# A change to a kernel

A Trainium2 kernel in Tile for eight cores. Each change is traced through the code before it is run; then its result is given, and at the end why.

## The inputs

From the reference program:

~~~python
kernel_name = 'mk_conv_attn_hybrid_d2_conv_nchw512_r4_565495'
~~~

The reference program's inputs, by name, type and shape, before any split over the cores:

~~~text
x: bfloat16 [8, 128, 16, 16]
L0_conv_wq: bfloat16 [64, 128]
L0_conv_bq: bfloat16 [64]
L0_conv_wk: bfloat16 [64, 128]
L0_conv_bk: bfloat16 [64]
L0_conv_wv: bfloat16 [128, 128]
L0_conv_wkm: bfloat16 [1, 128]
L0_conv_bkm: bfloat16 [1]
L0_conv_gamma: bfloat16 [1]
L1_attn_q_w: bfloat16 [128, 128]
L1_attn_q_b: bfloat16 [128]
L1_attn_k_w: bfloat16 [128, 128]
L1_attn_k_b: bfloat16 [128]
L1_attn_v_w: bfloat16 [128, 128]
L1_attn_v_b: bfloat16 [128]
L1_attn_out_w: bfloat16 [128, 128]
L1_attn_out_b: bfloat16 [128]
L1_ffn_router_w: bfloat16 [128, 8]
L1_ffn_w1: bfloat16 [8, 128, 256]
L1_ffn_w2: bfloat16 [8, 256, 128]
L1_ffn_w3: bfloat16 [8, 128, 256]
~~~

## The kernel

This version passes the check below.

~~~python
import math
from concourse import bass, mybir
from concourse.libnrt import (
    PhysicalAddress,
    get_dma_mask_from_physical,
    logical_to_physical_core_id,
)
BF = mybir.dt.bfloat16
F32 = mybir.dt.float32
ALU = mybir.AluOpType
ACT = mybir.ActivationFunctionType
AX = mybir.AxisListType
def input_shard_spec():
    return {}
def kernel(tc, ins, outs):
    nc = tc.nc
    out = outs[0]
    x = ins["x"].rearrange("b c h w -> c b (h w)")
    with (
        tc.tile_pool(name="const", bufs=1) as cp,
        tc.tile_pool(name="work", bufs=1) as wp,
        tc.tile_pool(name="psc", bufs=4, space=bass.MemoryType.PSUM) as pc,
        tc.tile_pool(name="psm", bufs=3, space=bass.MemoryType.PSUM) as pm,
        tc.tile_pool(name="psy", bufs=1, space=bass.MemoryType.PSUM) as py,
    ):
        def cbank(dt=F32):
            return pc.tile([128, 512 if dt == F32 else 1024], dt, tag="c", name="c")
        def mbank():
            return pm.tile([128, 512], F32, tag="m", name="m")
        def wt(shape, dt, name):
            return wp.tile(shape, dt, name=name)
        def load(eng, name, shape, src, dt=BF):
            t = cp.tile(shape, dt, name=name)
            eng.dma_start(out=t[:], in_=src)
            return t
        pid = nc.vector.partition_id()
        nc.scalar.preload_act_table_set("natural_log_exp_and_others")
        xh = [cp.tile([128, 4, 256], BF, name=f"xh{i}") for i in range(2)]
        wq = load(nc.sync, "wq", [64, 128], ins["L0_conv_wq"][:, :])
        wk = load(nc.scalar, "wk", [64, 128], ins["L0_conv_wk"][:, :])
        nc.gpsimd.dma_start(out=xh[0][:], in_=x[:, 0:4, :])
        nc.sync.dma_start(out=xh[1][:], in_=x[:, 4:8, :])
        bq = load(nc.scalar, "bq", [64, 1], ins["L0_conv_bq"].rearrange("(p o) -> p o", o=1))
        wkm = load(nc.scalar, "wkm", [128, 1], ins["L0_conv_wkm"].rearrange("o c -> c o"))
        wv = load(nc.sync, "wv", [128, 128], ins["L0_conv_wv"][:, :])
        gam = load(nc.sync, "gam", [128, 1], ins["L0_conv_gamma"][:].partition_broadcast(128))
        ident = cp.tile([128, 128], BF, name="ident")
        nc.vector.memset(ident[:], 1.0)
        nc.gpsimd.affine_select(out=ident[:], in_=ident[:], compare_op=ALU.is_equal, fill=0.0,
                                base=0, pattern=[[-1, 128]], channel_multiplier=1)
        aw, ab = {}, {}
        for n in ("q", "k", "v", "out"):
            aw[n] = load(nc.sync, f"{n}_w", [128, 128], ins[f"L1_attn_{n}_w"][:, :])
        for n in ("q", "k", "v"):
            ab[n] = load(nc.gpsimd, f"{n}_b", [128, 1], ins[f"L1_attn_{n}_b"].rearrange("(p o) -> p o", o=1))
        ob = load(nc.gpsimd, "out_b", [1, 128], ins["L1_attn_out_b"].rearrange("(o p) -> o p", o=1))
        rw = load(nc.gpsimd, "rw", [128, 8], ins["L1_ffn_router_w"][:, :])
        w1 = load(nc.sync, "w1", [128, 8, 256], ins["L1_ffn_w1"].rearrange("e d f -> d e f"))
        w3 = load(nc.sync, "w3", [128, 8, 256], ins["L1_ffn_w3"].rearrange("e d f -> d e f"))
        w2 = load(nc.sync, "w2", [128, 8, 2, 128], ins["L1_ffn_w2"].rearrange("e (p j) d -> p e j d", j=2))
        every = [cp.tile([128, 8, 128], BF, name=f"every{i}") for i in range(2)]
        for i in range(2):
            nc.vector.memset(every[i][:], 0.0)
        with tc.collective(replica_groups=[list(range(8))], shared_outs=[every[0][:], every[1][:]], sems=2) as cc:
            blk = cp.tile([128, 128], BF, name="blk")
            nc.vector.memset(blk[:], 1.0)
            b3 = blk[:].rearrange("p (h d) -> p h d", d=16)
            nc.gpsimd.affine_select(out=b3, in_=b3, compare_op=ALU.is_ge, fill=0.0, base=0,
                                    pattern=[[-16, 8], [0, 16]], channel_multiplier=1)
            nc.gpsimd.affine_select(out=b3, in_=b3, compare_op=ALU.is_ge, fill=0.0, base=15,
                                    pattern=[[16, 8], [0, 16]], channel_multiplier=-1)
            wd = cp.tile([128, 8, 128], BF, name="wd")
            for d in range(8):
                nc.gpsimd.tensor_scalar(wd[:, d, :], blk[:], math.cos(math.pi / 16 * d), 1.0, ALU.mult, ALU.mult)
            identh = cp.tile([128, 128], BF, name="identh")
            nc.gpsimd.tensor_scalar(identh[:], ident[:], 0.5, 1.0, ALU.mult, ALU.mult)
            identf = cp.tile([128, 128], F32, name="identf")
            nc.gpsimd.tensor_copy(identf[:], ident[:])
            ones = cp.tile([1, 128], BF, name="ones")
            nc.vector.memset(ones[:], 1.0)
            eps5 = cp.tile([128, 1], F32, name="eps5")
            nc.vector.memset(eps5[:], 1e-5)
            mhalf = cp.tile([128, 1], F32, name="mhalf")
            nc.vector.memset(mhalf[:], -0.5)
            kpad = cp.tile([128, 352], BF, name="kpad")
            vpad = cp.tile([128, 352], BF, name="vpad")
            nc.vector.memset(kpad[:, 0:96], 0.0)
            nc.vector.memset(vpad[:, 0:96], 0.0)
            mt_ps = cbank()
            nc.tensor.matmul(mt_ps[:, 0:128], lhsT=wq[:], rhs=wk[:], start=True, stop=True)
            nc.tensor.matmul(mt_ps[:, 128:129], lhsT=wk[:], rhs=bq[:], start=True, stop=True)
            mt = cp.tile([128, 128], BF, name="mt")
            nc.vector.tensor_scalar_mul(mt[:], mt_ps[:, 0:128], 0.125)
            u = cp.tile([128, 1], F32, name="u")
            nc.vector.scalar_tensor_tensor(u[:], mt_ps[:, 128:129], 0.125, wkm[:], ALU.mult, ALU.add)
            gamf = cp.tile([128, 1], F32, name="gamf")
            nc.vector.tensor_copy(gamf[:], gam[:])
            wvT = cp.tile([128, 128], BF, name="wvT")
            awT = cp.tile([128, 4, 128], BF, name="awT")
            abf = cp.tile([128, 3], F32, name="abf")
            rwf = cp.tile([128, 8], F32, name="rwf")
            def prep_wv():
                ps = cbank(BF)
                nc.tensor.transpose(ps[:, 0:128], wv[:], ident[:])
                nc.vector.tensor_scalar_mul(wvT[:], ps[:, 0:128], gamf[:])
            def prep_attn():
                ps = cbank(BF)
                for i, n in enumerate(("q", "k", "v", "out")):
                    nc.tensor.transpose(ps[:, i * 128:(i + 1) * 128], aw[n][:], ident[:])
                nc.scalar.copy(awT[:].rearrange("p a b -> p (a b)"), ps[:, 0:512])
                for i, n in enumerate(("q", "k", "v")):
                    nc.gpsimd.tensor_copy(abf[:, i:i + 1], ab[n][:])
                nc.gpsimd.tensor_copy(rwf[:], rw[:])
            def rstd_act(var, tag):
                ln = wt([128, 1], F32, f"ln{tag}")
                r = wt([128, 1], F32, f"rstd{tag}")
                nc.scalar.activation(ln[:], var, ACT.Ln, bias=eps5[:])
                nc.scalar.activation(r[:], ln[:], ACT.Exp, scale=-0.5)
                return r
            def rstd_pool(var, tag):
                ve = wt([128, 1], F32, f"ve{tag}")
                r = wt([128, 1], F32, f"rstd{tag}")
                nc.vector.tensor_scalar_add(ve[:], var, 1e-5)
                nc.gpsimd.tensor_tensor(r[:], ve[:], mhalf[:], ALU.pow)
                return r
            def stats(src, tag):
                st = wt([128, 6], F32, f"st{tag}")
                mv = wt([128, 2], F32, f"mv{tag}")
                nc.vector.bn_stats(st[:], src)
                nc.vector.bn_aggr(mv[:], st[:])
                return mv
            X1, X2, X2T, CMB = {}, {}, {}, {}
            def l0(h):
                xs = xh[h]
                xo = wt([128, 4, 32], BF, f"xo{h}")
                nc.vector.tensor_copy(xo[:], xs[:, :, bass.ds(pid * 32, 32)])
                xof = xo[:].rearrange("p b m -> p (b m)")
                g_ps = cbank()
                nc.tensor.matmul(g_ps[:, 0:128], lhsT=mt[:], rhs=xof, start=True, stop=True)
                g = wt([128, 128], BF, f"g{h}")
                nc.vector.tensor_scalar_add(g[:], g_ps[:, 0:128], u[:])
                sim = cbank()
                for j in range(4):
                    nc.tensor.matmul(sim[32 * j:32 * j + 32, 0:256], lhsT=g[:, j * 32:(j + 1) * 32], rhs=xs[:, j, :],
                                     start=True, stop=True)
                nmax = wt([128, 1], F32, f"nmax{h}")
                nc.vector.tensor_reduce(nmax[:], sim[:, 0:256], axis=AX.X, op=ALU.max, negate=True)
                P = wt([128, 256], BF, f"P{h}")
                ssum = wt([128, 1], F32, f"ssum{h}")
                nc.scalar.activation(P[:], sim[:, 0:256], ACT.Exp, bias=nmax[:], accum_out=ssum[:])
                rs = wt([128, 1], F32, f"rs{h}")
                nc.vector.reciprocal(rs[:], ssum[:])
                if h == 0:
                    prep_wv()
                vT = wt([128, 4, 2, 128], BF, f"vT{h}")
                for p in range(2):
                    v_ps = cbank()
                    for i in range(4):
                        j, hh = divmod(p * 4 + i, 2)
                        nc.tensor.matmul(v_ps[:, i * 128:(i + 1) * 128], lhsT=xs[:, j, hh * 128:(hh + 1) * 128],
                                         rhs=wvT[:], start=True, stop=True)
                    dst = vT[:, 2 * p:2 * p + 2, :, :].rearrange("p a h o -> p (a h o)")
                    if p:
                        nc.vector.tensor_copy(dst, v_ps[:])
                    else:
                        nc.scalar.copy(dst, v_ps[:])
                xT_ps = cbank(BF)
                nc.tensor.transpose(xT_ps[:, 0:128], xof, ident[:])
                xT = wt([128, 128], BF, f"xT{h}")
                nc.scalar.copy(xT[:], xT_ps[:, 0:128])
                pt_ps = cbank(BF)
                for i in range(2):
                    nc.tensor.transpose(pt_ps[:, i * 128:(i + 1) * 128], P[:, i * 128:(i + 1) * 128], ident[:])
                PT = wt([128, 2, 128], BF, f"PT{h}")
                nc.vector.tensor_copy(PT[:].rearrange("p a b -> p (a b)"), pt_ps[:, 0:256])
                av = cbank()
                for j in range(4):
                    for i in range(2):
                        nc.tensor.matmul(av[32 * j:32 * j + 32, 0:128], lhsT=PT[:, i, 32 * j:32 * j + 32],
                                         rhs=vT[:, j, i, :], start=(i == 0), stop=(i == 1))
                x1 = wt([128, 128], F32, f"x1{h}")
                nc.vector.scalar_tensor_tensor(x1[:], av[:, 0:128], rs[:], xT[:], ALU.mult, ALU.add)
                X1[h] = x1
            def attn(h):
                x1 = X1[h]
                mv = stats(x1[:], f"a{h}")
                r = rstd_act(mv[:, 1:2], f"a{h}")
                xn = wt([128, 128], BF, f"xn{h}")
                nc.vector.tensor_scalar(xn[:], x1[:], mv[:, 0:1], r[:], ALU.subtract, ALU.mult)
                t_ps = cbank(BF)
                nc.tensor.transpose(t_ps[:, 0:128], xn[:], ident[:])
                lT = wt([128, 128], BF, f"lT{h}")
                nc.vector.tensor_copy(lT[:], t_ps[:, 0:128])
                if h == 0:
                    prep_attn()
                o = 96 + 128 * h
                q = wt([128, 128], BF, f"q{h}")
                ps = cbank()
                for i in range(3):
                    nc.tensor.matmul(ps[:, i * 128:(i + 1) * 128], lhsT=awT[:, i, :], rhs=lT[:], start=True, stop=True)
                nc.vector.tensor_scalar(q[:], ps[:, 0:128], abf[:, 0:1], 0.0, ALU.add, ALU.max)
                nc.scalar.activation(kpad[:, o:o + 128], ps[:, 128:256], ACT.Relu, bias=abf[:, 1:2])
                nc.scalar.activation(vpad[:, o:o + 128], ps[:, 256:384], ACT.Identity, bias=abf[:, 2:3])
                nd = 4 if h == 0 else 8
                def win(t, r0, n):
                    a = t[:, 32 * r0:32 * r0 + 128]
                    return bass.AP(a.tensor, a.offset, [a.ap[0], [32, n], [1, 128]])
                prod = wt([128, nd, 128], BF, f"prod{h}")
                T = wt([128, nd, 128], BF, f"T{h}")
                qb = q[:].unsqueeze(1).to_broadcast([128, 4, 128])
                for r0 in range(0, nd, 4):
                    nc.vector.tensor_tensor(prod[:, r0:r0 + 4, :], qb, win(kpad, r0, 4), ALU.mult)
                small = cbank()
                for r in range(nd):
                    d = nd - 1 - r
                    nc.tensor.matmul(small[:, 0:8], lhsT=prod[:, r, :], rhs=wd[:, d, ::16], start=(r == 0), stop=(r == nd - 1))
                rd = wt([128, 8], F32, f"rd{h}")
                nc.vector.tensor_scalar_max(rd[:], small[:, 0:8], 1e-6)
                nc.vector.reciprocal(rd[:], rd[:])
                rx = wt([128, 128], F32, f"rx{h}")
                nc.gpsimd.tensor_copy(rx[:].rearrange("p (a b) -> p a b", b=16),
                                      rd[:].unsqueeze(2).to_broadcast([128, 8, 16]))
                rb_ps = cbank()
                nc.tensor.matmul(rb_ps[:, 0:128], lhsT=rx[:], rhs=identf[:],
                                 start=True, stop=True)
                rb = wt([128, 128], F32, f"rb{h}")
                nc.scalar.copy(rb[:], rb_ps[:, 0:128])
                for r0 in range(0, nd, 4):
                    s_ps = cbank()
                    for i in range(4):
                        nc.tensor.matmul(s_ps[:, i * 128:(i + 1) * 128], lhsT=wd[:, nd - 1 - r0 - i, :], rhs=prod[:, r0 + i, :],
                                         start=True, stop=True)
                    nc.vector.tensor_tensor(T[:, r0:r0 + 4, :], s_ps[:].rearrange("p (a b) -> p a b", b=128), win(vpad, r0, 4),
                                            ALU.mult)
                num = cbank()
                for r in range(nd):
                    nc.tensor.matmul(num[:, 0:128], lhsT=ident[:], rhs=T[:, r, :], start=(r == 0), stop=(r == nd - 1))
                att = wt([128, 128], BF, f"att{h}")
                nc.vector.tensor_tensor(att[:], num[:, 0:128], rb[:], ALU.mult)
                ao = cbank()
                nc.tensor.matmul(ao[:, 0:128], lhsT=ones[:], rhs=ob[:], start=True, stop=False)
                nc.tensor.matmul(ao[:, 0:128], lhsT=att[:], rhs=awT[:, 3, :], start=False, stop=True)
                x2 = wt([128, 128], F32, f"x2{h}")
                nc.vector.tensor_tensor(x2[:], ao[:, 0:128], x1[:], ALU.add)
                X2[h] = x2
            def router(h):
                x2 = X2[h]
                mv = stats(x2[:], f"b{h}")
                r = rstd_act(mv[:, 1:2], f"b{h}") if h == 0 else rstd_pool(mv[:, 1:2], f"b{h}")
                xn = wt([128, 128], F32, f"yn{h}")
                nc.vector.tensor_scalar(xn[:], x2[:], mv[:, 0:1], r[:], ALU.subtract, ALU.mult)
                t_ps = cbank()
                nc.tensor.transpose(t_ps[:, 0:128], xn[:], identf[:])
                x2T = wt([128, 128], BF, f"x2T{h}")
                nc.vector.tensor_copy(x2T[:], t_ps[:, 0:128])
                x2Tf = wt([128, 128], F32, f"x2Tf{h}")
                nc.vector.tensor_copy(x2Tf[:], t_ps[:, 0:128])
                X2T[h] = x2T
                lg = cbank()
                nc.tensor.matmul(lg[:, 0:8], lhsT=x2Tf[:], rhs=rwf[:], start=True, stop=True)
                m8 = wt([128, 8], F32, f"m8{h}")
                nc.vector.max(m8[:], lg[:, 0:8])
                nb = wt([128, 1], F32, f"nb{h}")
                nc.vector.tensor_scalar(nb[:], m8[:, 0:1], m8[:, 1:2], -0.5, ALU.add, ALU.mult)
                th = wt([128, 8], F32, f"th{h}")
                nc.scalar.activation(th[:], lg[:, 0:8], ACT.Tanh, bias=nb[:])
                mk = wt([128, 8], F32, f"mk{h}")
                nc.vector.tensor_scalar(mk[:], lg[:, 0:8], m8[:, 1:2], None, ALU.is_ge)
                cmb = wt([128, 8], BF, f"cmb{h}")
                nc.vector.scalar_tensor_tensor(cmb[:], th[:], 1.0, mk[:], ALU.add, ALU.mult)
                CMB[h] = cmb
            Y, XS, MINE = {}, {}, {}
            def combine(h, half):
                if half == 0:
                    XS[h] = wt([128, 8, 128], BF, f"xs{h}")
                cb = mbank()
                for i in range(4):
                    e = half * 4 + i
                    nc.tensor.matmul(cb[:, i * 128:(i + 1) * 128], lhsT=CMB[h][:, e:e + 1].to_broadcast([128, 128]),
                                     rhs=identh[:], start=True, stop=True)
                x2b = X2T[h][:].unsqueeze(1).to_broadcast([128, 4, 128])
                dst = XS[h][:, half * 4:half * 4 + 4, :]
                if half == 0:
                    nc.vector.tensor_tensor(dst, cb[:].rearrange("p (a b) -> p a b", b=128), x2b, ALU.mult)
                else:
                    cs = wt([128, 4, 128], BF, f"cs{h}")
                    nc.scalar.copy(cs[:].rearrange("p a b -> p (a b)"), cb[:])
                    nc.gpsimd.tensor_tensor(dst, cs[:], x2b, ALU.mult)
            def moe_pair(h, p):
                if p == 0:
                    Y[h] = py.tile([128, 512], F32, tag="y", name="y")
                y = Y[h]
                gp = mbank()
                for i in range(2):
                    for j in range(2):
                        nc.tensor.matmul(gp[:, (2 * i + j) * 128:(2 * i + j + 1) * 128], lhsT=w1[:, 2 * p + i, j::2],
                                         rhs=X2T[h][:], start=True, stop=True)
                sg = wt([128, 512], BF, f"sg{h}{p}")
                nc.scalar.activation(sg[:], gp[:], ACT.Silu)
                if p in (0, 1):
                    combine(h, p)
                up = mbank()
                for i in range(2):
                    for j in range(2):
                        nc.tensor.matmul(up[:, (2 * i + j) * 128:(2 * i + j + 1) * 128], lhsT=w3[:, 2 * p + i, j::2],
                                         rhs=XS[h][:, 2 * p + i, :], start=True, stop=True)
                hb = wt([128, 512], BF, f"hb{h}{p}")
                nc.vector.tensor_tensor(hb[:], up[:], sg[:], ALU.mult)
                if p == 0:
                    nc.tensor.matmul(y[:, 0:128], lhsT=X2[h][:], rhs=identf[:], start=True, stop=False)
                for i in range(2):
                    for j in range(2):
                        nc.tensor.matmul(y[:, 0:128], lhsT=w2[:, 2 * p + i, j, :],
                                         rhs=hb[:, (2 * i + j) * 128:(2 * i + j + 1) * 128],
                                         start=False, stop=(p == 3 and i == 1 and j == 1))
            def finish(h):
                MINE[h] = wt([128, 128], BF, f"mine{h}")
                nc.vector.tensor_copy(MINE[h][:], Y[h][:, 0:128])
            def gather(h):
                recv = cc.sems[h]
                for arm in tc.SwitchCoreId([mybir.EngineType.Pool]):
                    rank = arm.logical % 8
                    base = arm.logical - rank
                    def phys(r):
                        return logical_to_physical_core_id(base + r, arm.node_id_4)
                    if rank == 0:
                        cc.wait_entry_barrier(synchronizes=[every[h][:]])
                        n = sum(bin(get_dma_mask_from_physical(phys(r), phys(0))).count("1") for r in range(1, 8))
                        cc.wait_inc(recv, n, acquire=[every[h][:]])
                    else:
                        pa = PhysicalAddress.from_phys(phys(0), node_id=arm.node_id_4)
                        cc.remote_dma(every[h][:, rank, :], MINE[h][:], remote_sem=recv, pid=pa.pnc, routing_id=pa.rid,
                                      dma_engine_mask=get_dma_mask_from_physical(arm.pa.phys, pa.phys))
            od = out.rearrange("b c h w -> c b (h w)")
            def store(h, engs):
                fin = wt([128, 4, 256], BF, f"fin{h}")
                f4 = fin[:].rearrange("p b (r m) -> p b r m", r=8)
                nc.gpsimd.tensor_copy(f4[:, :, 0, :], MINE[h][:].rearrange("p (b m) -> p b m", b=4))
                ev = every[h][:].rearrange("p r (b m) -> p b r m", b=4)
                n = len(engs)
                for i, (ce, de) in enumerate(engs):
                    sl = slice(i * 4 // n, (i + 1) * 4 // n)
                    for b in range(sl.start, sl.stop):
                        cpf = ce.copy if ce is nc.scalar else ce.tensor_copy
                        cpf(f4[:, b, 1:8, :], ev[:, b, 1:8, :])
                    de.dma_start(out=od[:, 4 * h + sl.start:4 * h + sl.stop, :], in_=fin[:, sl, :])
            l0(0)
            attn(0)
            router(0)
            nc.scalar.preload_act_table_set("silu_and_others")
            l0(1)
            attn(1)
            router(1)
            for p in range(4):
                moe_pair(0, p)
            finish(0)
            moe_pair(1, 0)
            moe_pair(1, 1)
            gather(0)
            store(0, [(nc.gpsimd, nc.sync)])
            moe_pair(1, 2)
            moe_pair(1, 3)
            finish(1)
            gather(1)
            store(1, [(nc.vector, nc.sync), (nc.scalar, nc.scalar)])
~~~

## The check

Each version is built for the chip and then run in the instruction-level simulator with its race detector on. The run must end, and the outputs must be finite and agree with the reference within bounds. A version can fail by a data race, a semaphore race, a deadlock, NaN or inf, wrong values, a read of memory that it has not written, or a refusal by the build. The simulator fills memory that was never written with NaN and refuses most reads of bytes that still belong to an earlier tile. Tile gives a tile its slot at its first write; tiles of one tag take their slots in the order in which the code first writes them, while other ready work may be reordered; a deadlock over slots is found when the kernel is built.

## Change 1, to the kernel above

~~~diff
--- before.py
+++ after.py
@@ -19,14 +19,15 @@
     with (
         tc.tile_pool(name="const", bufs=1) as cp,
         tc.tile_pool(name="work", bufs=1) as wp,
-        tc.tile_pool(name="psc", bufs=4, space=bass.MemoryType.PSUM) as pc,
+        tc.tile_pool(name="psa", bufs=2, space=bass.MemoryType.PSUM) as pa_,
+        tc.tile_pool(name="psb", bufs=2, space=bass.MemoryType.PSUM) as pb_,
         tc.tile_pool(name="psm", bufs=3, space=bass.MemoryType.PSUM) as pm,
         tc.tile_pool(name="psy", bufs=1, space=bass.MemoryType.PSUM) as py,
     ):
-        def cbank(dt=F32):
-            return pc.tile([128, 512 if dt == F32 else 1024], dt, tag="c", name="c")
-        def mbank():
-            return pm.tile([128, 512], F32, tag="m", name="m")
+        def cbank(h, dt=F32):
+            return (pa_, pb_)[h].tile([128, 512 if dt == F32 else 1024], dt, tag=f"c{h}", name=f"c{h}")
+        def mbank(dt=F32):
+            return pm.tile([128, 512 if dt == F32 else 1024], dt, tag="m", name="m")
         def wt(shape, dt, name):
             return wp.tile(shape, dt, name=name)
         def load(eng, name, shape, src, dt=BF):
@@ -34,16 +35,16 @@
             eng.dma_start(out=t[:], in_=src)
             return t
         pid = nc.vector.partition_id()
-        nc.scalar.preload_act_table_set("natural_log_exp_and_others")
+        nc.scalar.preload_act_table_set("exp_and_others")
         xh = [cp.tile([128, 4, 256], BF, name=f"xh{i}") for i in range(2)]
-        wq = load(nc.sync, "wq", [64, 128], ins["L0_conv_wq"][:, :])
+        nc.sync.dma_start(out=xh[0][:], in_=x[:, 0:4, :])
         wk = load(nc.scalar, "wk", [64, 128], ins["L0_conv_wk"][:, :])
-        nc.gpsimd.dma_start(out=xh[0][:], in_=x[:, 0:4, :])
+        wq = load(nc.scalar, "wq", [64, 128], ins["L0_conv_wq"][:, :])
+        bq = load(nc.gpsimd, "bq", [64, 1], ins["L0_conv_bq"].rearrange("(p o) -> p o", o=1))
+        wkm = load(nc.gpsimd, "wkm", [128, 1], ins["L0_conv_wkm"].rearrange("o c -> c o"))
+        gam = load(nc.gpsimd, "gam", [128, 1], ins["L0_conv_gamma"][:].partition_broadcast(128))
         nc.sync.dma_start(out=xh[1][:], in_=x[:, 4:8, :])
-        bq = load(nc.scalar, "bq", [64, 1], ins["L0_conv_bq"].rearrange("(p o) -> p o", o=1))
-        wkm = load(nc.scalar, "wkm", [128, 1], ins["L0_conv_wkm"].rearrange("o c -> c o"))
         wv = load(nc.sync, "wv", [128, 128], ins["L0_conv_wv"][:, :])
-        gam = load(nc.sync, "gam", [128, 1], ins["L0_conv_gamma"][:].partition_broadcast(128))
         ident = cp.tile([128, 128], BF, name="ident")
         nc.vector.memset(ident[:], 1.0)
         nc.gpsimd.affine_select(out=ident[:], in_=ident[:], compare_op=ALU.is_equal, fill=0.0,
@@ -54,13 +55,11 @@
         for n in ("q", "k", "v"):
             ab[n] = load(nc.gpsimd, f"{n}_b", [128, 1], ins[f"L1_attn_{n}_b"].rearrange("(p o) -> p o", o=1))
         ob = load(nc.gpsimd, "out_b", [1, 128], ins["L1_attn_out_b"].rearrange("(o p) -> o p", o=1))
-        rw = load(nc.gpsimd, "rw", [128, 8], ins["L1_ffn_router_w"][:, :])
+        rw = load(nc.sync, "rw", [128, 8], ins["L1_ffn_router_w"][:, :])
         w1 = load(nc.sync, "w1", [128, 8, 256], ins["L1_ffn_w1"].rearrange("e d f -> d e f"))
         w3 = load(nc.sync, "w3", [128, 8, 256], ins["L1_ffn_w3"].rearrange("e d f -> d e f"))
         w2 = load(nc.sync, "w2", [128, 8, 2, 128], ins["L1_ffn_w2"].rearrange("e (p j) d -> p e j d", j=2))
         every = [cp.tile([128, 8, 128], BF, name=f"every{i}") for i in range(2)]
-        for i in range(2):
-            nc.vector.memset(every[i][:], 0.0)
         with tc.collective(replica_groups=[list(range(8))], shared_outs=[every[0][:], every[1][:]], sems=2) as cc:
             blk = cp.tile([128, 128], BF, name="blk")
             nc.vector.memset(blk[:], 1.0)
@@ -78,15 +77,11 @@
             nc.gpsimd.tensor_copy(identf[:], ident[:])
             ones = cp.tile([1, 128], BF, name="ones")
             nc.vector.memset(ones[:], 1.0)
-            eps5 = cp.tile([128, 1], F32, name="eps5")
-            nc.vector.memset(eps5[:], 1e-5)
-            mhalf = cp.tile([128, 1], F32, name="mhalf")
-            nc.vector.memset(mhalf[:], -0.5)
             kpad = cp.tile([128, 352], BF, name="kpad")
             vpad = cp.tile([128, 352], BF, name="vpad")
             nc.vector.memset(kpad[:, 0:96], 0.0)
             nc.vector.memset(vpad[:, 0:96], 0.0)
-            mt_ps = cbank()
+            mt_ps = mbank()
             nc.tensor.matmul(mt_ps[:, 0:128], lhsT=wq[:], rhs=wk[:], start=True, stop=True)
             nc.tensor.matmul(mt_ps[:, 128:129], lhsT=wk[:], rhs=bq[:], start=True, stop=True)
             mt = cp.tile([128, 128], BF, name="mt")
@@ -100,28 +95,20 @@
             abf = cp.tile([128, 3], F32, name="abf")
             rwf = cp.tile([128, 8], F32, name="rwf")
             def prep_wv():
-                ps = cbank(BF)
+                ps = mbank(BF)
                 nc.tensor.transpose(ps[:, 0:128], wv[:], ident[:])
                 nc.vector.tensor_scalar_mul(wvT[:], ps[:, 0:128], gamf[:])
             def prep_attn():
-                ps = cbank(BF)
+                ps = mbank(BF)
                 for i, n in enumerate(("q", "k", "v", "out")):
                     nc.tensor.transpose(ps[:, i * 128:(i + 1) * 128], aw[n][:], ident[:])
                 nc.scalar.copy(awT[:].rearrange("p a b -> p (a b)"), ps[:, 0:512])
                 for i, n in enumerate(("q", "k", "v")):
                     nc.gpsimd.tensor_copy(abf[:, i:i + 1], ab[n][:])
                 nc.gpsimd.tensor_copy(rwf[:], rw[:])
-            def rstd_act(var, tag):
-                ln = wt([128, 1], F32, f"ln{tag}")
+            def rstd(var, tag):
                 r = wt([128, 1], F32, f"rstd{tag}")
-                nc.scalar.activation(ln[:], var, ACT.Ln, bias=eps5[:])
-                nc.scalar.activation(r[:], ln[:], ACT.Exp, scale=-0.5)
-                return r
-            def rstd_pool(var, tag):
-                ve = wt([128, 1], F32, f"ve{tag}")
-                r = wt([128, 1], F32, f"rstd{tag}")
-                nc.vector.tensor_scalar_add(ve[:], var, 1e-5)
-                nc.gpsimd.tensor_tensor(r[:], ve[:], mhalf[:], ALU.pow)
+                nc.gpsimd.tensor_scalar(r[:], var, 1e-5, -0.5, ALU.add, ALU.pow)
                 return r
             def stats(src, tag):
                 st = wt([128, 6], F32, f"st{tag}")
@@ -135,11 +122,11 @@
                 xo = wt([128, 4, 32], BF, f"xo{h}")
                 nc.vector.tensor_copy(xo[:], xs[:, :, bass.ds(pid * 32, 32)])
                 xof = xo[:].rearrange("p b m -> p (b m)")
-                g_ps = cbank()
+                g_ps = cbank(h)
                 nc.tensor.matmul(g_ps[:, 0:128], lhsT=mt[:], rhs=xof, start=True, stop=True)
                 g = wt([128, 128], BF, f"g{h}")
                 nc.vector.tensor_scalar_add(g[:], g_ps[:, 0:128], u[:])
-                sim = cbank()
+                sim = cbank(h)
                 for j in range(4):
                     nc.tensor.matmul(sim[32 * j:32 * j + 32, 0:256], lhsT=g[:, j * 32:(j + 1) * 32], rhs=xs[:, j, :],
                                      start=True, stop=True)
@@ -148,13 +135,16 @@
                 P = wt([128, 256], BF, f"P{h}")
                 ssum = wt([128, 1], F32, f"ssum{h}")
                 nc.scalar.activation(P[:], sim[:, 0:256], ACT.Exp, bias=nmax[:], accum_out=ssum[:])
+                if h == 1:
+                    dummy = wt([128, 1], F32, "dummy")
+                    nc.scalar.activation(dummy[:], ssum[:], ACT.Silu)
                 rs = wt([128, 1], F32, f"rs{h}")
                 nc.vector.reciprocal(rs[:], ssum[:])
                 if h == 0:
                     prep_wv()
                 vT = wt([128, 4, 2, 128], BF, f"vT{h}")
                 for p in range(2):
-                    v_ps = cbank()
+                    v_ps = mbank()
                     for i in range(4):
                         j, hh = divmod(p * 4 + i, 2)
                         nc.tensor.matmul(v_ps[:, i * 128:(i + 1) * 128], lhsT=xs[:, j, hh * 128:(hh + 1) * 128],
@@ -164,16 +154,16 @@
                         nc.vector.tensor_copy(dst, v_ps[:])
                     else:
                         nc.scalar.copy(dst, v_ps[:])
-                xT_ps = cbank(BF)
+                xT_ps = mbank(BF)
                 nc.tensor.transpose(xT_ps[:, 0:128], xof, ident[:])
                 xT = wt([128, 128], BF, f"xT{h}")
                 nc.scalar.copy(xT[:], xT_ps[:, 0:128])
-                pt_ps = cbank(BF)
+                pt_ps = cbank(h, BF)
                 for i in range(2):
                     nc.tensor.transpose(pt_ps[:, i * 128:(i + 1) * 128], P[:, i * 128:(i + 1) * 128], ident[:])
                 PT = wt([128, 2, 128], BF, f"PT{h}")
                 nc.vector.tensor_copy(PT[:].rearrange("p a b -> p (a b)"), pt_ps[:, 0:256])
-                av = cbank()
+                av = cbank(h)
                 for j in range(4):
                     for i in range(2):
                         nc.tensor.matmul(av[32 * j:32 * j + 32, 0:128], lhsT=PT[:, i, 32 * j:32 * j + 32],
@@ -184,10 +174,10 @@
             def attn(h):
                 x1 = X1[h]
                 mv = stats(x1[:], f"a{h}")
-                r = rstd_act(mv[:, 1:2], f"a{h}")
+                r = rstd(mv[:, 1:2], f"a{h}")
                 xn = wt([128, 128], BF, f"xn{h}")
                 nc.vector.tensor_scalar(xn[:], x1[:], mv[:, 0:1], r[:], ALU.subtract, ALU.mult)
-                t_ps = cbank(BF)
+                t_ps = cbank(h, BF)
                 nc.tensor.transpose(t_ps[:, 0:128], xn[:], ident[:])
                 lT = wt([128, 128], BF, f"lT{h}")
                 nc.vector.tensor_copy(lT[:], t_ps[:, 0:128])
@@ -195,7 +185,7 @@
                     prep_attn()
                 o = 96 + 128 * h
                 q = wt([128, 128], BF, f"q{h}")
-                ps = cbank()
+                ps = cbank(h)
                 for i in range(3):
                     nc.tensor.matmul(ps[:, i * 128:(i + 1) * 128], lhsT=awT[:, i, :], rhs=lT[:], start=True, stop=True)
                 nc.vector.tensor_scalar(q[:], ps[:, 0:128], abf[:, 0:1], 0.0, ALU.add, ALU.max)
@@ -210,7 +200,7 @@
                 qb = q[:].unsqueeze(1).to_broadcast([128, 4, 128])
                 for r0 in range(0, nd, 4):
                     nc.vector.tensor_tensor(prod[:, r0:r0 + 4, :], qb, win(kpad, r0, 4), ALU.mult)
-                small = cbank()
+                small = cbank(h)
                 for r in range(nd):
                     d = nd - 1 - r
                     nc.tensor.matmul(small[:, 0:8], lhsT=prod[:, r, :], rhs=wd[:, d, ::16], start=(r == 0), stop=(r == nd - 1))
@@ -220,24 +210,24 @@
                 rx = wt([128, 128], F32, f"rx{h}")
                 nc.gpsimd.tensor_copy(rx[:].rearrange("p (a b) -> p a b", b=16),
                                       rd[:].unsqueeze(2).to_broadcast([128, 8, 16]))
-                rb_ps = cbank()
+                rb_ps = cbank(h)
                 nc.tensor.matmul(rb_ps[:, 0:128], lhsT=rx[:], rhs=identf[:],
                                  start=True, stop=True)
                 rb = wt([128, 128], F32, f"rb{h}")
                 nc.scalar.copy(rb[:], rb_ps[:, 0:128])
                 for r0 in range(0, nd, 4):
-                    s_ps = cbank()
+                    s_ps = cbank(h)
                     for i in range(4):
                         nc.tensor.matmul(s_ps[:, i * 128:(i + 1) * 128], lhsT=wd[:, nd - 1 - r0 - i, :], rhs=prod[:, r0 + i, :],
                                          start=True, stop=True)
                     nc.vector.tensor_tensor(T[:, r0:r0 + 4, :], s_ps[:].rearrange("p (a b) -> p a b", b=128), win(vpad, r0, 4),
                                             ALU.mult)
-                num = cbank()
+                num = cbank(h)
                 for r in range(nd):
                     nc.tensor.matmul(num[:, 0:128], lhsT=ident[:], rhs=T[:, r, :], start=(r == 0), stop=(r == nd - 1))
                 att = wt([128, 128], BF, f"att{h}")
                 nc.vector.tensor_tensor(att[:], num[:, 0:128], rb[:], ALU.mult)
-                ao = cbank()
+                ao = cbank(h)
                 nc.tensor.matmul(ao[:, 0:128], lhsT=ones[:], rhs=ob[:], start=True, stop=False)
                 nc.tensor.matmul(ao[:, 0:128], lhsT=att[:], rhs=awT[:, 3, :], start=False, stop=True)
                 x2 = wt([128, 128], F32, f"x2{h}")
@@ -246,17 +236,17 @@
             def router(h):
                 x2 = X2[h]
                 mv = stats(x2[:], f"b{h}")
-                r = rstd_act(mv[:, 1:2], f"b{h}") if h == 0 else rstd_pool(mv[:, 1:2], f"b{h}")
+                r = rstd(mv[:, 1:2], f"b{h}")
                 xn = wt([128, 128], F32, f"yn{h}")
                 nc.vector.tensor_scalar(xn[:], x2[:], mv[:, 0:1], r[:], ALU.subtract, ALU.mult)
-                t_ps = cbank()
+                t_ps = cbank(h)
                 nc.tensor.transpose(t_ps[:, 0:128], xn[:], identf[:])
                 x2T = wt([128, 128], BF, f"x2T{h}")
                 nc.vector.tensor_copy(x2T[:], t_ps[:, 0:128])
                 x2Tf = wt([128, 128], F32, f"x2Tf{h}")
                 nc.vector.tensor_copy(x2Tf[:], t_ps[:, 0:128])
                 X2T[h] = x2T
-                lg = cbank()
+                lg = cbank(h)
                 nc.tensor.matmul(lg[:, 0:8], lhsT=x2Tf[:], rhs=rwf[:], start=True, stop=True)
                 m8 = wt([128, 8], F32, f"m8{h}")
                 nc.vector.max(m8[:], lg[:, 0:8])
@@ -345,10 +335,9 @@
                         cpf(f4[:, b, 1:8, :], ev[:, b, 1:8, :])
                     de.dma_start(out=od[:, 4 * h + sl.start:4 * h + sl.stop, :], in_=fin[:, sl, :])
             l0(0)
+            l0(1)
             attn(0)
             router(0)
-            nc.scalar.preload_act_table_set("silu_and_others")
-            l0(1)
             attn(1)
             router(1)
             for p in range(4):
~~~

### Trace

1. The diff, hunk by hunk.
 - PSUM pools: `psc` (4) becomes `psa` (2, tag `c0`) and `psb` (2, tag `c1`); `mbank` takes a dtype.
 - Loads: the preloaded set becomes `exp_and_others`; `xh[0]`, `wq`, `bq`, `wkm`, `gam` and `rw` change issuing engine or order.
 - The loop `nc.vector.memset(every[i][:], 0.0)` is removed.
 - `eps5` and `mhalf` are removed; `mt_ps`, `prep_wv` and `prep_attn` move to tag `m`.
 - `rstd_act` and `rstd_pool` become one `rstd` on gpsimd.
 - `l0`: `g_ps`, `sim`, `pt_ps` and `av` use `c{h}`; `v_ps` and `xT_ps` use `m`; a `dummy` Silu is added for h=1.
 - `attn` and `router`: `cbank(h)` throughout.
 - Order: `l0(1)` runs before `attn(0)`; the silu preload is gone.

2. Does PSUM still fit? The pools hold 2 + 2 + 3 + 1 = 8 banks. A tile is 512 × 4 = 2048 bytes or 1024 × 2 = 2048 bytes, one bank each. The Trainium skill's PSUM page gives 8 banks of 2 KiB per partition, so the space is exactly filled.

3. Can two slots of `c0` deadlock? The first writes run g, sim, pt, av, t, ps, small, rb, s, num, ao, t, lg. `pt` (third) needs g's slot, freed by the read into `g[:]`, which `sim` needs anyway. `av` needs sim's slot, freed by the max and the Exp, and `PT` needs that Exp. `small` needs t's slot, freed by `lT`. `rb_ps` needs ps's slot, freed by q, kpad and vpad, none of which depends on a later bank. `s_ps` needs small's slot, freed by `rd`. `num` takes rb_ps's slot, freed by the ACT copy. No tile waits on a later one.

4. The same for `c1` with nd = 8: `s_ps` is taken twice. The first takes small's slot, the second rb_ps's slot, freed by `rb`. `num` takes the first s_ps's slot, freed by its `T` multiply. The chain goes forward only.

5. Tag `m`, three slots: mt, wv, v, v, xT, then v, v, xT for h=1, then prep_attn, then gp, cb, up. Each is drained by one copy, multiply or Silu, except mt, which `mt` and `u` both read. The fourth, the second v, takes mt's slot, freed by `mt` and `u`, which g needs first. In `moe_pair(0, 0)` the order is gp, cb0, up; `up` needs `XS`, which comes from cb0, already held. In p = 1, gp and cb1 follow, each taking a drained slot. No cycle appears.

6. Is the new order correct for kpad and vpad? `attn(0)` writes columns 96–223 and `attn(1)` writes 224–351; h=1's windows start at 32·r, r = 0..7, the last covering 224–351. `attn(0)` still precedes `attn(1)`, so columns 0–223 have a writer. `prep_wv` runs in `l0(0)` before `l0(1)` needs `wvT`; `prep_attn` runs in `attn(0)`, before `attn(1)`.

7. `rstd`: gpsimd reads `mv[:, 1:2]`, SBUF float32, and computes (var + 1e-5)^-0.5. The operand is not in PSUM, which gpsimd could not touch. The former code already used `ALU.pow` on gpsimd, though in tensor_tensor form; the Trainium skill does not say whether the tensor_scalar form accepts it. Variance is non-negative, so the value is finite. `eps5` and `mhalf` have no remaining users.

8. `dummy`: Silu of `ssum`, written by the preceding Exp's accumulator; at least 1 because the row maximum gives exp(0). The value is finite and nobody reads `dummy`. The Trainium skill's ScalarE page says a back-end pass places a load before each activation that needs one.

9. The moved loads write the same names with the same shapes. All consumers read through the tile, so the dependency follows the tile and not the queue. `rw` is still read in `prep_attn` only.

10. Removed memset: who now writes `every[h]`? The remaining lines are `cc.remote_dma(every[h][:, rank, :], MINE[h][:], ..., pid=pa.pnc` in the arms for rank 1 to 7, and the two waits in rank 0's arm. `phys(0)` is the target, so the bytes land in core 0's SBUF: slots 1, 2, ..., 7. Nothing targets core 3's `every`, nor that of any core 1–7.

11. On core 0: the reads are `cpf(f4[:, b, 1:8, :], ev[:, b, 1:8, :])`. Slots 1–7 are read, all seven filled after `cc.wait_inc(recv, n, acquire=[every[h][:]])`. Slot 0 of `every` is never read; `f4[:, :, 0, :]` comes from `MINE[h]`. Core 0 needs no memset.

12. On core 3, as a middle rank: is `store` guarded by rank? `store(0, [(nc.gpsimd, nc.sync)])` stands outside `gather`'s `SwitchCoreId`, so it runs on every core. There `ev[:, 0, 1:8, :]` reads 7 × 32 bf16 values per partition for b = 0, likewise b = 1, 2, 3; with h = 1 the same on `every[1]`. The removed memset was their only local writer. Core 3's arm holds only a send whose destination lies in core 0. Cores 1 to 7 therefore copy never-written bytes into `fin` and send them to `out`.

13. Could `shared_outs` initialise them? The printed lines give it only as a declaration of receive buffers, and the earlier version zeroed them explicitly before it. No printed line fills them. The gpsimd copy into `fin[:, :, 32:256]` would then read never-written bytes. Whether the comparison looks at any core but 0 is not printed, but the read itself is of unwritten bytes.

14. Weighing: the bank split, tag orders, moved loads and `rstd` values close; the gpsimd tensor_scalar `pow` keeps a small doubt at the build. The removed memset leaves cores 1–7 reading slots 1–7 of `every` with no writer, on every schedule, first in `store(0)`. The forecast is a failure by a read of never-written memory.

Verdict before the run: it reads memory that it has not written, or goes out of bounds (chance of passing: 27 in 100).

### Result

The version was refused by the build.

~~~text
AssertionError: tensor_scalar on nc.gpsimd: op0=add and op1=pow must each be one of bypass, add, subtract, mult, max, min, is_equal, is_gt, is_ge, is_le, is_lt, the Pool engine's TENSOR_SCALAR op set (neuron-cc: NCC_IXCG966 "Instruction engine check failed (Pool)"; a bit-vector op pair is a Vector-engine-only form there, NCC_IBIR766). not_equal and the bit-vector ops run on nc.vector.tensor_scalar; divide, pow, mod and abs_max on neither engine's tensor_scalar
~~~

## Trying a fix

The message says that `op1=pow` is outside the Pool engine's `tensor_scalar` set; `op0=add` is inside it. The line is `nc.gpsimd.tensor_scalar(r[:], var, 1e-5, -0.5, ALU.add, ALU.pow)`, and the change set it off by folding the former add and `tensor_tensor` power into one instruction. The vector form takes no `pow` either. A repair can put the power in a `tensor_tensor` against a tile of -0.5, with the add before it; the earlier version built that form. The other gpsimd `tensor_scalar` calls use `mult` twice. The refusal came before any run, so it also hid the separate fault of steps 10 to 12: cores 1 to 7 read slots 1 to 7 of `every`, whose only local writer was the deleted memset. That deletion is itself the fault, so the loop returns.

~~~diff
--- before.py
+++ after.py
@@ -61,4 +61,6 @@
         w2 = load(nc.sync, "w2", [128, 8, 2, 128], ins["L1_ffn_w2"].rearrange("e (p j) d -> p e j d", j=2))
         every = [cp.tile([128, 8, 128], BF, name=f"every{i}") for i in range(2)]
+        for i in range(2):
+            nc.vector.memset(every[i][:], 0.0)
         with tc.collective(replica_groups=[list(range(8))], shared_outs=[every[0][:], every[1][:]], sems=2) as cc:
             blk = cp.tile([128, 128], BF, name="blk")
@@ -78,4 +80,6 @@
             ones = cp.tile([1, 128], BF, name="ones")
             nc.vector.memset(ones[:], 1.0)
+            mhalf = cp.tile([128, 1], F32, name="mhalf")
+            nc.vector.memset(mhalf[:], -0.5)
             kpad = cp.tile([128, 352], BF, name="kpad")
             vpad = cp.tile([128, 352], BF, name="vpad")
@@ -109,5 +113,7 @@
             def rstd(var, tag):
                 r = wt([128, 1], F32, f"rstd{tag}")
-                nc.gpsimd.tensor_scalar(r[:], var, 1e-5, -0.5, ALU.add, ALU.pow)
+                ve = wt([128, 1], F32, f"ve{tag}")
+                nc.vector.tensor_scalar_add(ve[:], var, 1e-5)
+                nc.gpsimd.tensor_tensor(r[:], ve[:], mhalf[:], ALU.pow)
                 return r
             def stats(src, tag):
~~~

All four normalisations now use the add and power forms that the passing kernel built for h = 1, and `every` has a writer on every core before the collective. The added SBUF is five tiles of one float32 column. The new risks lie in what the refusal hid: the split PSUM tags under the new order, the table set name and the `dummy` Silu. The slot chains of steps 3 to 5 go forward, so passing is likely. Chance of passing: 86 in 100.

The patched version passed the check.

The run confirms that the add and `tensor_tensor` pair builds and that the patched version passes; it was not run on a chip. The patch cures the fault, and gives up the one-instruction `rstd` and the removal of the zero fill. The sentence "That deletion is itself the fault" goes too far: the fault that the message reports is the `pow`, and the deletion is a second fault argued from steps 10 to 12, which no run tested alone. No other gpsimd `tensor_scalar` needs mending.

## Why change 1 failed

The rule that decides is the builder's: each op of a `tensor_scalar` must be in the set of the engine that issues it, whatever the data or the schedule. It comes from the message. Before the change `rstd_pool` kept the power in a `tensor_tensor` with `mhalf` as second operand, and `rstd_act` reached the same value through Ln and Exp, so neither put the power in a `tensor_scalar`.

On a chip. The build refuses this version, so no program exists and nothing reaches a chip.

The trace in hindsight. Step 7 reached the deciding line and left it open, checking memory space and finiteness instead; step 14 reduced the question to "a small doubt". That `ALU.pow` was accepted in a gpsimd `tensor_tensor` does not show that `tensor_scalar` accepts it. The removed lines argued for caution: `rstd_pool` spent an extra tile, an extra instruction and the constant tile `mhalf` on the power, while the kernel's other gpsimd `tensor_scalar` calls use only `ALU.mult`.

Steps 10 to 13 named a second fault, the removed memset of `every`. The patched version puts the zero fill back, so what the version would have done without it was not run. Step 14 ranked that read first, although a build refusal comes before any read, so its forecast of the kind of failure was false. The slot orders of steps 3 to 5 agree with the patched version's pass, which would not have come with a deadlock over slots.

To carry over. When a change writes a `tensor_scalar`, for instance by fusing two instructions, check each ALU op against the set which that instruction accepts on that engine; `pow` accepted in gpsimd's `tensor_tensor` does not carry over to `tensor_scalar`.
